# A change to a kernel

A Trainium2 kernel in raw Bass. Each change is traced through the code before it is run; then its result is given, and at the end why.

## The inputs

From the reference program:

~~~python
kernel_name = 'mk_adj_ffn_d2_adj_r2_c61b6f'
~~~

The reference program's inputs, by name, type and shape:

~~~text
x: float32 [128, 64, 128]
adj: float32 [128, 64, 64]
L0_gnn_epsilon: float32 []
L0_gnn_W1: float32 [128, 512]
L0_gnn_b1: float32 [512]
L0_gnn_rms_weight: float32 [512]
L0_gnn_W2: float32 [512, 128]
L0_gnn_b2: float32 [128]
L0_ffn_W1: float32 [128, 512]
L0_ffn_b1: float32 [512]
L0_ffn_Wg: float32 [512, 8]
L0_ffn_bg: float32 [8]
L0_ffn_Wd: float32 [8, 512, 128]
L0_ffn_bd: float32 [8, 128]
L1_gnn_W: float32 [128, 128]
L1_gnn_b: float32 [128]
L1_ffn_Wr: float32 [128, 8]
L1_ffn_br: float32 [8]
L1_ffn_W1: float32 [8, 128, 256]
L1_ffn_b1: float32 [8, 256]
L1_ffn_W2: float32 [8, 256, 128]
L1_ffn_b2: float32 [8, 128]
L1_ffn_gamma: float32 [128]
L1_ffn_beta: float32 [128]
~~~

## The kernel

This version passes the check below. Parts that the changes do not touch are left out, as marked.

~~~python
from contextlib import ExitStack
import concourse.bass as bass
from concourse import mybir
F32 = mybir.dt.float32
F16 = mybir.dt.float16
I32 = mybir.dt.int32
U32 = mybir.dt.uint32
ALU = mybir.AluOpType
ACT = mybir.ActivationFunctionType
AX = mybir.AxisListType
P = 128
GRAPHS, NODES, D = 128, 64, 128
HID = 512
EXPERTS = 8
FF = 256
TOKENS = GRAPHS * NODES
TILES = TOKENS // P
PER = 4
GROUPS = TILES // PER
WIDE = PER * P
CH = HID // P
# ... lines 22 to 30 left out
BATCHES = (TILES + EXPERTS + PER - 1) // PER
# ... lines 32 to 34 left out
REGION = EXPERTS * STRIDE + (BLOCKS - TILES) * P
class Group:
    LIMIT = GROUPS
    def __init__(self, i, off):
        self.i, self.off = i, off
        self.parity = off % 2
        self.half = i + off // 2
        self.n = i * 2 + off
    def plus(self, k):
        return type(self)(self.i, self.off + k)
    def live(self):
        return not isinstance(self.n, int) or 0 <= self.n < self.LIMIT
    def tile(self, t):
        return self.n * PER + t
class Batch(Group):
    LIMIT = BATCHES
def behind(g, t, k):
    return g.plus((t - k) // PER), (t - k) % PER
def reached(eng, sem, count):
    if not isinstance(count, int) or count > 0:
        eng.wait_ge(sem, count)
def over_groups(eng, body, lead, tail, kind=Group, ahead=1):
    pairs = (kind.LIMIT - lead - ahead) // 2
    for n in range(lead):
        body(kind(0, n))
    with eng.Fori(0, pairs) as i:
        body(kind(i, lead))
        body(kind(i, lead + 1))
    for n in range(lead + 2 * pairs, kind.LIMIT + tail):
        body(kind(0, n))
def build(nc, x_in, adj_in, eps_in, gw1_in, gb1_in, rms_in, gw2_in, gb2_in, fw1_in, fb1_in, wg_in,
# ... lines 66 to 70 left out
    def sem(name):
        return ctx.enter_context(nc.semaphore(name))
# ... lines 73 to 75 left out
        def take(self, *shape, dt=F32):
            n = 1
            for s in shape:
                n *= s
            words = n if dt == F32 else n // 2
            v = self.tensor[:, self.at:self.at + words]
            self.at += words
            if dt == F16:
                v = v.bitcast(F16)
            if len(shape) == 2:
                v = v.rearrange("p (a b) -> p a b", b=shape[1])
            if len(shape) == 3:
                v = v.rearrange("p (a b c) -> p a b c", b=shape[1], c=shape[2])
            return v
    with ctx:
        X = sb("X", [P, TILES, D])
        XN3 = sb("XN3", [P, TILES, D])
        ROWS_IN = nc.dram_tensor("rows_in", (REGION, D), F32)
        ROWS_OUT = nc.dram_tensor("rows_out", (BLOCKS * P, D), F32)
        ADJH = sb("ADJH", [P, TILES, P], F16)
        ADJL = sb("ADJL", [P, TILES, P], F16)
        GW1 = [sb(f"GW1{s}", [P, HID], F16) for s in "HL"]
        GW2 = [sb(f"GW2{s}", [P, CH, D], F16) for s in "HL"]
        FW1 = [sb(f"FW1{s}", [P, HID], F16) for s in "HL"]
# ... lines 100 to 105 left out
        assert PIECES == GROUPS and PIECE == 2 * FF == WIDE
        EBIAS = sb("EBIAS", [P, FF + D], F16)
        CHOSEN = sb("CHOSEN", [P, TILES, 2 * TOPK], F16)
        ROWS = dict(gb1=HID, gb2=D, nb=D, bd=EXPERTS * D)
        row_at, n_rows = {}, 0
        for k, n in ROWS.items():
            row_at[k] = n_rows
            n_rows += n
        BROW = sb("BROW", [2, n_rows], F16)
        ROWS_A = row_at["nb"]
# ... lines 116 to 118 left out
        IDENT = sb("IDENT", [P, P])
# ... lines 120 to 128 left out
        POS = sb("POS", [P, TILES], U32)
        PROB = sb("PROB", [P, TILES])
# ... lines 131 to 136 left out
        RMSW = sb("RMSW", [P, HID])
# ... lines 138 to 144 left out
        DEG = sb("DEG", [P, TILES])
        DIS = sb("DIS", [P, TILES])
        MEANT = sb("MEANT", [P, GRAPHS])
        IDX = sb("IDX", [P, 2 * TOPK, TILES], I32)
        TABLE = IDX[:].rearrange("p a b -> p (a b)").rearrange("p (k b) -> p k b", b=P)
        IDENT16 = sb("IDENT16", [P, P], F16)
        WTOP = sb("WTOP", [P, TILES, 2 * TOPK])
        SLOT3 = sb("SLOT3", [P, 2 * TOPK * PIECE])
        WORK = sb("WORK", [P, WORK_WORDS])
        PS = ctx.enter_context(nc.psum_tensor("PS", [P, 8, 512], F32))
        S_EXP = XN3[:, :, :].rearrange("p a b -> p (a b)").rearrange("p (j w) -> p j w", w=PIECE)
        near = Carve(X[:, :, :].rearrange("p a b -> p (a b)")[:, 3 * WIDE:])
        S_GW1 = near.take(HID)
        S_GW2 = near.take(CH, D)
        late = Carve(SLOT3[:])
        S_FW1 = late.take(HID)
        S_WG = late.take(CH, EXPERTS)
        S_NW = late.take(D)
        S_EB = late.take(FF + D)
        WORK_A = WORK_WORDS - 3 * WIDE
        a = Carve(WORK[:, WORK_A:])
        A_ADJ = [a.take(PER, P) for _ in range(2)]
# ... lines 167 to 172 stand in the diff
        A_GL = [a2.take(WIDE, dt=F16) for _ in range(2)]
        A_SS = [a2.take(1) for _ in range(2)]
        A_SE = [a2.take(1) for _ in range(2)]
        A_RS = [a2.take(1) for _ in range(2)]
        A_STATS = [a2.take(PER, 6) for _ in range(2)]
        A_MV = [a2.take(PER, 2) for _ in range(2)]
        A_VE = [a2.take(PER) for _ in range(2)]
# ... lines 180 to 194 stand in the diff
        B_XH = b.take(WIDE, dt=F16)
        B_XL = b.take(WIDE, dt=F16)
        B_H = b.take(CH, WIDE)
        LOGITS = b.take(TILES, EXPERTS)
        LOGIT_MAX = b.take(PER, 1)
        FIRST = b.take(PER, 1)
        MARK = b.take(PER, EXPERTS)
        PLACE = b.take(PER, EXPERTS)
# ... lines 203 to 209 left out
        PLACES = b.take(TILES)
        T_MOVE = b.take(EXPERTS)
        T_OVER = b.take(TILES, EXPERTS)
        T_PLACE = b.take(TILES)
        ZERO = b.take(D)
        PROB_MAX = b.take(TILES, 1)
        PROB_Z = b.take(TILES, EXPERTS)
        PROB_E = b.take(TILES, EXPERTS)
        PROB_SUM = b.take(TILES, 1)
# ... lines 219 to 225 left out
        assert s_x.at <= TILES * D
# ... lines 227 to 241 left out
        C_DIS = c.take(TILES)
# ... lines 243 to 263 left out
        R_FIRST, R_SECOND = r.take(1), r.take(1)
        R_NUMBERS = r.take(4)
        R_DIAG = r.take(4, P)
        R_ONEHOT = r.take(TOPK, P)
        assert 2048 + d.at + r.at <= WORK_WORDS
        w_near, w_late = sem("weights_near"), sem("weights_late")
        w_experts_l0, w_experts_l1 = sem("weights_experts_l0"), sem("weights_experts_l1")
        const_done, pool_step, row_scale = sem("constants_done"), sem("pool_step"), sem("row_scale_ready")
        buffers_clear = sem("buffers_clear")
# ... lines 273 to 278 stand in the diff
            "offd", "deg", "dis",
# ... lines 280 to 286 stand in the diff
            "h", "gelu", "logitsT", "logitsT_out", "logits", "lg", "step", "onehot", "rank", "pos")}
        zeroed, scattered, cleared = sem("B_zeroed"), sem("B_scattered"), sem("B_cleared")
        T = {k: sem("T_" + k) for k in ("ends", "tails", "step", "numbers", "rows", "table", "places", "z", "exp", "prob")}
        S = {k: sem("S_" + k) for k in (
            "xT", "xT_hi", "xT_lo", "h", "gelu", "h_hi", "h_lo", "y", "out")}
        s_rows = [sem("S_rows_even"), sem("S_rows_odd")]
        s_weights = [sem(f"S_weights_{t}") for t in range(PER)]
        s_store = [sem("S_store_even"), sem("S_store_odd")]
        gathered = [sem("C_gathered_even"), sem("C_gathered_odd")]
        C = {k: sem("C_" + k) for k in (
            "x2", "mv", "veps", "rstd", "nb", "xn", "xT", "xT_hi", "xT_lo",
            "dis", "h", "h_hi", "h_lo", "y", "x3")}
        E = {k: sem("E_" + k) for k in (
            "mv", "veps", "rstd", "nb", "xn", "xT", "xT_hi", "xT_lo", "mean", "means")}
        R = {k: sem("R_" + k) for k in (
            "logits", "z", "exp", "step", "weights", "loads",
            "diagonal", "rows", "go")}
        fetched = [sem(f"D_fetched_{t}") for t in range(PER)]
        DD = {k: sem("D_" + k) for k in (
# ... lines 306 to 323 left out
        def _(sp):
            sp.wait_ge(buffers_clear, 2)
            def a_load(g):
                reached(sp, load[g.parity], g.half * 48)
                reached(sp, A["adjT"], g.n - 1)
                reached(sp, A["offd"], g.n - 1)
                if isinstance(g.n, int) and g.n == 2:
                    sp.wait_ge(prep_done, 3)
                sp.dma_start(X[:, bass.ds(g.n * PER, PER), :], x_view[:, bass.ds(g.n * PER, PER), :]).then_inc(load[g.parity], 16)
                for half in range(2):
                    s = slice(half * NODES, (half + 1) * NODES)
                    sp.dma_start(A_ADJ[g.parity][s, :, s], adj_view[half, :, bass.ds(g.n * PER, PER), :]).then_inc(load[g.parity], 16)
                if isinstance(g.n, int) and g.n == 2:
                    late_weights()
                if isinstance(g.n, int) and g.n == 3:
                    l1_expert_weights()
            def late_weights():
                sp.wait_ge(buffers_clear, 3)
                for dst, src in ((S_FW1, fw1_in), (S_WG, wg_in.rearrange("(c p) e -> p c e", p=P)), (S_NW, nw_in),
# ... lines 343 to 347 left out
                    sp.dma_start(dst, src).then_inc(w_late, 16)
                for name, src in (("nb", nb_in), ("bd", bd_in.rearrange("e d -> (e d)"))):
                    at = row_at[name] - ROWS_A
                    sp.dma_start(S_ROWB[:, at:at + ROWS[name]], src.partition_broadcast(2)).then_inc(w_late, 16)
                for c in range(CH):
                    sp.dma_start(S_EXP[:, 0:EXPERTS, c * D:(c + 1) * D],
                                 wd_in.rearrange("e (c p) d -> c p e d", p=P)[c]).then_inc(w_experts_l0, 16)
            def l1_expert_weights():
                sp.dma_start(S_EXP[:, L1_PIECE:, 0:FF], ew1_in.rearrange("e d f -> d e f")).then_inc(w_experts_l1, 16)
# ... lines 357 to 363 stand in the diff
            sp.wait_ge(T["tails"], 1)
            ends = nc.values_load_multi_w_load_instructions(
                ENDS[0:1, :], engines=[mybir.EngineType.SP], min_val=0, max_val=REGION - P,
                skip_runtime_bounds_check_because="clamped where it is written")[1]
            for e in range(EXPERTS):
                sp.dma_start(ROWS_IN[bass.ds(ends[e], P), :], ZERO).then_inc(cleared, 16)
            sp.wait_ge(cleared, (EXPERTS + 1) * 16)
            sp.wait_ge(scattered, TILES * 16)
            sp.wait_ge(T["table"], 1)
# ... lines 373 to 378 left out
            def s_load(q):
                rows = block_numbers(q, 1, REGION // P - 1)
                reached(sp, S["xT"], q.n - 1)
                for t in range(PER):
                    sp.dma_start(S_X[q.parity][:, t], block_rows(ROWS_IN, rows[t])).then_inc(s_rows[q.parity], 16)
            def s_fetch(q):
                experts = block_numbers(q, 0, EXPERTS - 1)
                for t in range(PER):
                    reached(sp, S["y"], q.tile(t) - 3)
                    sp.dma_start(S_W[t], WEXP[:, bass.ds(experts[t], 1), :].rearrange("p a b -> p (a b)")).then_inc(s_weights[t], 16)
            saved = ROWS_OUT.rearrange("(b p) d -> p b d", p=P)
            def s_save(q):
                sp.wait_ge(S["out"], q.n + 1)
                sp.dma_start(saved[:, bass.ds(q.n * PER, PER), :], S_Y[q.parity]).then_inc(s_store[q.parity], 16)
# ... lines 393 to 401 left out
            over_groups(sp, s_body, 3, 1, Batch, 2)
            sp.wait_ge(R["go"], 1)
            def d_body(g):
                if g.live():
                    experts = [experts_of(g.tile(0), PER, k, mybir.EngineType.SP) for k in range(FETCHED)]
                    for t in range(PER):
                        reached(sp, DD["y"], g.tile(t) - 3)
                        for k in range(FETCHED):
                            sp.dma_start(SLOT[t][:, k], expert_weights(experts[k][t])).then_inc(fetched[t], 16)
                dn = g.plus(-3)
                if dn.live():
                    sp.wait_ge(DD["out"], dn.n + 1)
                    sp.dma_start(out_view[:, bass.ds(dn.n * PER, PER), :], D_O[dn.parity]).then_inc(store[dn.parity], 16)
            over_groups(sp, d_body, 4, 3)
            for j in range(2):
                sp.wait_ge(store[j], GROUPS // 2 * 16)
        @block.gpsimd
        def _(pool):
# ... lines 420 to 422 left out
            nc.gpsimd.memset(IDENT[:], 0.0).then_inc(pool_step, 1)
# ... lines 424 to 428 left out
            nc.gpsimd.affine_select(out=IDENT[:], in_=IDENT[:], compare_op=ALU.not_equal, fill=1.0, base=0,
# ... lines 430 to 448 left out
            def power(dst, src, ready, at, s_out, k):
                pool.wait_ge(ready, at)
                nc.gpsimd.tensor_tensor(dst, src, NEGH[:, 0:k], ALU.pow).then_inc(s_out, 1)
# ... lines 452 to 459 left out
            def a_xlo(g):
# ... lines 461 to 464 left out
                nc.gpsimd.tensor_tensor(A_XL[j], A_XN[j], A_XH[j], ALU.subtract).then_inc(A["xn_lo"], 1)
# ... lines 466 to 468 left out
            def a_body(g):
                for t in range(PER):
                    if g.live():
                        n = g.tile(t)
                        power(A_RS[t % 2], A_SE[t % 2], A["seps"], n + 1, A["rs"], 1)
                    if t == 0 and g.plus(1).live():
                        a_xlo(g.plus(1))
                        a_offd(g.plus(1))
                    if t == 2 and g.plus(2).live():
                        a_rstd(g.plus(2))
                    if t == 3 and g.plus(1).live():
                        a_deg(g.plus(1))
                    if isinstance(g.n, int) and g.n == GROUPS and t == 0:
                        ln_power(Group(0, 0), "B", B)
                    if t == 1 and g.plus(-1).live():
                        piece_lo_part(g.plus(-1))
            def piece_lo_part(g):
                pool.wait_ge(piece_scaled, g.n + 1)
                nc.gpsimd.tensor_tensor(WEXP[:, bass.ds(g.n, 1), PIECE:2 * PIECE], S_EXP[:, bass.ds(g.n, 1), :], WEXP[:, bass.ds(g.n, 1), 0:PIECE],
                                        ALU.subtract).then_inc(piece_lo, 1)
            a_offd(Group(0, 0))
            a_rstd(Group(0, 0))
            a_xlo(Group(0, 0))
            a_deg(Group(0, 0))
            a_rstd(Group(0, 1))
            over_groups(pool, a_body, 2, 1)
# ... lines 495 to 500 left out
            for n in range(1, 3):
                ln_power(Group(0, n), "B", B)
            for n in range(GROUPS + 2):
                g = Group(0, n)
# ... lines 505 to 517 left out
            for n in range(2):
                c_gather(Group(0, n))
            for n in range(-2, GROUPS + 3):
                g = Group(0, n)
# ... lines 522 to 547 left out
            over_groups(pool, d_body, 2, 0)
        @block.scalar
        def _(act):
# ... lines 551 to 556 left out
            def near_hi():
                act.wait_ge(w_near, NEAR)
                act.wait_ge(row_scale, 1)
                nc.scalar.activation(M_ROWA, S_ROWA, ACT.Copy, scale=ROWSCALE[:, 0:1]).then_inc(prep_hi, 1)
                for dst, src in ((GW1[0][:], S_GW1), (GW2[0][:], S_GW2)):
                    nc.scalar.activation(dst, src, ACT.Copy, scale=SCALE).then_inc(prep_hi, 1)
            def late_hi():
                act.wait_ge(w_late, LATE)
                nc.scalar.activation(FW1[0][:], S_FW1, ACT.Copy, scale=SCALE).then_inc(prep_hi, 1)
            def late_rows_hi():
                nc.scalar.activation(M_ROWB, S_ROWB, ACT.Copy, scale=ROWSCALE[:, 0:1]).then_inc(prep_hi, 1)
                nc.scalar.activation(EBIAS[:], S_EB, ACT.Copy, scale=SCALE).then_inc(prep_hi, 1)
            def piece(g):
# ... lines 570 to 572 left out
                nc.scalar.activation(WEXP[:, bass.ds(g.n, 1), 0:PIECE], S_EXP[:, bass.ds(g.n, 1), :], ACT.Copy, scale=SCALE)
                nc.scalar.activation(S_EXP[:, bass.ds(g.n, 1), :], S_EXP[:, bass.ds(g.n, 1), :], ACT.Copy, scale=SCALE).then_inc(piece_scaled, 1)
            def adj_hi(g):
                act.wait_ge(A["adjT"], g.n + 1)
                nc.scalar.activation(ADJH[:, bass.ds(g.n * PER, PER), :], PS[:, 0, :].rearrange("p (a b) -> p a b", b=P), ACT.Copy).then_inc(A["adj_hi"], 1)
            def xn_hi(g):
                act.wait_ge(A["xn"], g.n + 1)
                reached(act, A["agg"], g.n - 1)
                nc.scalar.activation(A_XH[g.parity], A_XN[g.parity], ACT.Copy).then_inc(A["xn_hi"], 1)
            def agg_hi(g):
                act.wait_ge(A["agg"], g.n + 1)
                reached(act, A["h"], g.tile(-4))
                nc.scalar.activation(A_GH[g.parity], PS[:, 1, :], ACT.Copy).then_inc(A["agg_hi"], 1)
            def a_body(g):
                for t in range(PER):
                    if g.live():
                        n = g.tile(t)
                        act.wait_ge(A["h"], n + 1)
                        reached(act, A["rs"], n - 1)
                        reached(act, A["sq"], n - 1)
                        nc.scalar.activation(A_JUNK[t % 2], PS[:, 2 + t % 2, :], ACT.Square, scale=UNSCALE * HID ** -0.5,
                                             accum_out=A_SS[t % 2]).then_inc(A["sq"], 1)
                    if t == 0 and g.plus(1).live():
                        adj_hi(g.plus(1))
                    g1, t1 = behind(g, t, 1)
# ... lines 598 to 606 stand in the diff
                        piece(g.plus(-1))
                    if g1.live():
                        n = g1.tile(t1)
                        act.wait_ge(A["norm"], n + 1)
                        nc.scalar.activation(A_H[t1], A_H[t1], ACT.Silu).then_inc(A["silu"], 1)
                    if t == 2 and g.plus(1).live():
                        agg_hi(g.plus(1))
                if isinstance(g.n, int) and g.n == GROUPS - 1:
                    late_hi()
            adj_hi(Group(0, 0))
            xn_hi(Group(0, 0))
            near_hi()
            agg_hi(Group(0, 0))
            over_groups(act, a_body, 2, 1)
            def ln_normalise(dst, src, k, at, sems):
                act.wait_ge(sems["nb"], at)
                for t in range(PER):
                    last = nc.scalar.activation(dst(t), src(t), ACT.Identity, bias=NORM[k]["nb"][:, t:t + 1], scale=NORM[k]["rs"][:, t:t + 1])
# ... lines 625 to 629 left out
            def b_x_hi(g):
                act.wait_ge(B["xT"], g.n + 1)
                reached(act, B["h"], g.n * CH)
                nc.scalar.activation(B_XH, PS[:, 4, :], ACT.Copy).then_inc(B["xT_hi"], 1)
# ... lines 634 to 637 left out
            def b_logits_out(g):
                act.wait_ge(B["logitsT"], g.n + 1)
                reached(act, B["logits"], g.n)
                nc.scalar.activation(B_LT, PS[0:EXPERTS, 1, :], ACT.Copy).then_inc(B["logitsT_out"], 1)
# ... lines 642 to 652 left out
            b_norm(Group(0, 0))
            late_rows_hi()
            b_norm(Group(0, 1))
            b_x_hi(Group(0, 0))
            b_norm(Group(0, 2))
            act.wait_ge(prep_done, 4)
            for c in range(CH):
                b_gelu(Group(0, 0), c)
            b_x_hi(Group(0, 1))
            for n in range(GROUPS):
                b_body(Group(0, n))
            act.wait_ge(T["z"], 1)
            nc.scalar.activation(PROB_E, PROB_Z, ACT.Exp).then_inc(T["exp"], 1)
            def s_x_hi(q):
                act.wait_ge(S["xT"], q.n + 1)
                reached(act, S["h"], (q.n - 1) * CH)
                nc.scalar.activation(S_XH[q.parity], PS[:, 0, :], ACT.Copy).then_inc(S["xT_hi"], 1)
            def s_gelu(q, c):
                act.wait_ge(S["h"], q.n * CH + c + 1)
                reached(act, S["h_lo"], q.n * CH - CH + c + 1)
# ... lines 673 to 675 left out
                nc.scalar.activation(S_HH[q.parity][:, c], S_H[:, c], ACT.Copy).then_inc(S["h_hi"], 1)
# ... lines 677 to 687 left out
            over_groups(act, s_body, 3, 0, Batch, 2)
# ... lines 689 to 691 left out
            def c_x_hi(g):
                act.wait_ge(C["xT"], g.n + 1)
                reached(act, C["h"], g.n)
                nc.scalar.activation(C_XH, PS[:, 0, :], ACT.Copy).then_inc(C["xT_hi"], 1)
            def c_h_hi(g):
# ... lines 697 to 699 left out
                for t in range(PER):
                    nc.scalar.activation(C_HH[g.parity][:, t], PS[:, 2 + 3 * g.parity, t * D:(t + 1) * D], ACT.Copy, scale=C_DIS[:, bass.ds(g.n * PER + t, 1)]).then_inc(C["h_hi"], 1)
# ... lines 702 to 704 left out
            def e_x_hi(g):
                act.wait_ge(E["xT"], g.n + 1)
                nc.scalar.activation(ADJH[:, bass.ds(g.n * PER, PER), :], PS[:, 1, :].rearrange("p (a b) -> p a b", b=P), ACT.Copy).then_inc(E["xT_hi"], 1)
# ... lines 708 to 718 left out
            for n in range(-1, GROUPS + 3):
                c_body(Group(0, n))
            for n, (dst, src) in enumerate(((R_E, R_Z), (R_E2, R_Z2), (R_EGAP, R_GAP))):
                act.wait_ge(R["z"], n + 1)
                nc.scalar.activation(dst, src, ACT.Exp).then_inc(R["exp"], 1)
# ... lines 724 to 744 left out
            over_groups(act, d_body, 4, 2)
        @block.vector
        def _(dve):
            def split_rows(dst, staged, masked):
                return nc.vector.scalar_tensor_tensor(dst, staged, SCALE, masked, ALU.mult, ALU.subtract)
            def near_lo():
                dve.wait_ge(w_near, NEAR)
                nc.vector.tensor_scalar(EPSI, IDENT[:], EPSC[:, 0:1], None, ALU.mult)
# ... lines 753 to 756 left out
                nc.vector.tensor_tensor(EPSL[:], EPSI, EPSH[:], ALU.subtract).then_inc(prep_done, 1)
                dve.wait_ge(prep_hi, 1)
                split_rows(BROW[:, 0:ROWS_A], S_ROWA, M_ROWA)
                for n, (dst, src) in enumerate(((GW1, S_GW1), (GW2, S_GW2))):
                    dve.wait_ge(prep_hi, n + 2)
                    nc.vector.scalar_tensor_tensor(dst[1][:], src, SCALE, dst[0][:], ALU.mult, ALU.subtract).then_inc(prep_done, 1)
            def late_lo():
                dve.wait_ge(prep_hi, 4)
                nc.vector.scalar_tensor_tensor(FW1[1][:], S_FW1, SCALE, FW1[0][:], ALU.mult, ALU.subtract)
# ... lines 766 to 768 left out
                nc.vector.scalar_tensor_tensor(NWT[1][:], PS[:, 0, 0:D], SCALE, NWT[0][:], ALU.mult, ALU.subtract)
                nc.vector.tensor_copy(FB1[:], PS[:, 0, D:D + CH]).then_inc(prep_done, 1)
            def late_rows_lo():
                dve.wait_ge(prep_hi, 5)
                split_rows(BROW[:, ROWS_A:], S_ROWB, M_ROWB)
                dve.wait_ge(prep_hi, 6)
                rows = slice(LO_ROW, LO_ROW + EXPERTS)
                nc.vector.scalar_tensor_tensor(EBIAS[rows, :], S_EB[rows, :], SCALE, EBIAS[rows, :], ALU.mult, ALU.subtract)
# ... lines 777 to 787 left out
            def normalise(dst, tiles, mv, rs, s_out):
                for t in range(PER):
                    last = nc.vector.tensor_scalar(dst(t), tiles(t), mv[:, t, 0:1], rs[:, t:t + 1], ALU.subtract, ALU.mult)
# ... lines 791 to 810 left out
            def a_adjlo(g):
                dve.wait_ge(A["adj_hi"], g.n + 1)
                s = bass.ds(g.n * PER, PER)
                nc.vector.tensor_tensor(ADJL[:, s, :], PS[:, 0, :].rearrange("p (a b) -> p a b", b=P), ADJH[:, s, :], ALU.subtract).then_inc(A["adj_lo"], 1)
            def a_agglo(g):
                dve.wait_ge(A["agg_hi"], g.n + 1)
                reached(dve, A["h"], g.tile(-4))
                nc.vector.tensor_tensor(A_GL[g.parity], PS[:, 1, :], A_GH[g.parity], ALU.subtract).then_inc(A["agg_lo"], 1)
            def a_body(g):
                up = g.plus(1)
                for t in range(PER):
                    g1, t1 = behind(g, t, 1)
                    g2, t2 = behind(g, t, 2)
                    if t == 0 and up.live():
                        a_xn(up)
# ... lines 826 to 832 stand in the diff
                        a_stats(g.plus(2))
                    if g.live():
                        dve.wait_ge(A["sq"], g.tile(t) + 1)
                        nc.vector.tensor_scalar(A_SE[t % 2], A_SS[t % 2], RMS_EPS, None, ALU.add).then_inc(A["seps"], 1)
                    if t == 3 and up.live():
                        a_agglo(up)
                    if t == 1 and up.live():
# ... lines 840 to 852 stand in the diff
                        ln_stats(g0, "B", B)
                    if isinstance(g.n, int) and g.n == GROUPS and t == 2:
                        ln_shift("B", 1, B)
                if isinstance(g.n, int) and g.n == GROUPS - 1:
                    late_lo()
            def a_out(g):
                dve.wait_ge(A["y"], g.tile(PER))
                s = bass.ds(g.n * PER, PER)
                nc.vector.scalar_tensor_tensor(X[:, s, :], PS[:, 6 + g.parity, :].rearrange("p (a b) -> p a b", b=D), UNSCALE, X[:, s, :],
                                               ALU.mult, ALU.add).then_inc(A["x1"], 1)
            g0 = Group(0, 0)
            a_stats(g0)
            dve.wait_ge(const_done, 1)
            nc.vector.tensor_scalar(HALVES[:, 0:1], LANE[:], float(NODES), None, ALU.is_lt)
            nc.vector.tensor_scalar(HALVES[:, 1:2], LANE[:], float(NODES), None, ALU.is_ge)
            nc.vector.tensor_scalar(ROWSCALE[:], IDENT[0:2, 1:2], SCALE, None, ALU.mult).then_inc(row_scale, 1)
            a_adjlo(g0)
            a_xn(g0)
            a_deg(g0)
# ... lines 872 to 878 stand in the diff
                ln_stats(g, "B", B)
            def b_xlo(g):
                dve.wait_ge(B["xT_hi"], g.n + 1)
                reached(dve, B["h"], g.n * CH)
                nc.vector.tensor_tensor(B_XL, PS[:, 4, :], B_XH, ALU.subtract).then_inc(B["xT_lo"], 1)
            wide = [P, PER, EXPERTS]
            STEPS = 6
            def b_step(g, k, ins):
                ins.then_inc(B["step"], 1)
# ... lines 888 to 931 left out
            for n in range(GROUPS + 2):
                b_body(Group(0, n))
# ... lines 934 to 942 left out
            table(nc.vector.tensor_tensor(T_COUNT, PS[:, 7, 0:EXPERTS], EXPERT_ROW[:], ALU.subtract))
# ... lines 944 to 956 left out
            table(nc.vector.tensor_tensor(T_NUMBERS[:, 1:2], T_NUMBERS[:, 1:2], T_BEFORE, ALU.subtract))
            for k in range(2):
                last = nc.vector.tensor_scalar(T_DIAG[:, k], IDENT[:], T_NUMBERS[:, k:k + 1], None, ALU.mult)
# ... lines 960 to 963 left out
            all_wide = [P, TILES, EXPERTS]
# ... lines 965 to 969 left out
            dve.wait_ge(scattered, TILES * 16)
            nc.vector.tensor_tensor(POS[:], PLACES, T_PLACE, ALU.add).then_inc(T["places"], 1)
            table(nc.vector.tensor_reduce(PROB_MAX[:, :, 0], LOGITS, AX.X, ALU.max))
            nc.vector.tensor_tensor(PROB_Z, LOGITS, PROB_MAX.broadcast_to(all_wide), ALU.subtract).then_inc(T["z"], 1)
# ... lines 974 to 976 left out
            def s_xlo(q):
                dve.wait_ge(S["xT_hi"], q.n + 1)
                reached(dve, S["h"], (q.n - 1) * CH)
                nc.vector.tensor_tensor(S_XL[q.parity], PS[:, 0, :], S_XH[q.parity], ALU.subtract).then_inc(S["xT_lo"], 1)
            def s_hlo(q, c):
                dve.wait_ge(S["h_hi"], q.n * CH + c + 1)
                nc.vector.tensor_tensor(S_HL[q.parity][:, c], S_H[:, c], S_HH[q.parity][:, c], ALU.subtract).then_inc(S["h_lo"], 1)
# ... lines 984 to 1001 left out
            over_groups(dve, s_body, 3, 0, Batch, 2)
# ... lines 1003 to 1013 left out
            def c_xlo(g):
                dve.wait_ge(C["xT_hi"], g.n + 1)
                reached(dve, C["h"], g.n)
                nc.vector.tensor_tensor(C_XL, PS[:, 0, :], C_XH, ALU.subtract).then_inc(C["xT_lo"], 1)
            def c_hlo(g):
                dve.wait_ge(C["h_hi"], g.n * PER + PER)
                reached(dve, C["y"], g.n - 1)
                for t in range(PER):
                    last = nc.vector.scalar_tensor_tensor(C_HL[g.parity][:, t], PS[:, 2 + 3 * g.parity, t * D:(t + 1) * D], C_DIS[:, bass.ds(g.n * PER + t, 1)], C_HH[g.parity][:, t], ALU.mult, ALU.subtract)
                last.then_inc(C["h_lo"], 1)
# ... lines 1024 to 1034 left out
            def e_xlo(g):
                dve.wait_ge(E["xT_hi"], g.n + 1)
                s = bass.ds(g.n * PER, PER)
                nc.vector.tensor_tensor(ADJL[:, s, :], PS[:, 1, :].rearrange("p (a b) -> p a b", b=P), ADJH[:, s, :], ALU.subtract).then_inc(E["xT_lo"], 1)
# ... lines 1039 to 1055 left out
            dve.wait_ge(A["dis"], GROUPS)
            nc.vector.tensor_scalar(C_DIS, DIS[:], UNSCALE, None, ALU.mult).then_inc(C["dis"], 1)
            for n in range(-2, GROUPS + 4):
                c_body(Group(0, n))
            dve.wait_ge(E["mean"], GROUPS)
# ... lines 1061 to 1066 left out
            def softmax(src, z, e, out, n, one):
                then(nc.vector.tensor_reduce(one[0], src, AX.X, ALU.max))
                nc.vector.tensor_scalar(z, src, one[0], None, ALU.subtract).then_inc(R["z"], 1)
# ... lines 1070 to 1086 left out
            nc.vector.tensor_tensor(R_GAP, R_TOP[:, 1:2], R_TOP[:, 0:1], ALU.subtract).then_inc(R["z"], 1)
            then(nc.vector.tensor_copy(R_NUMBERS[:, 0:2], R_TOPI[:, 0:2]))
            for q in range(TOPK):
                nc.vector.tensor_scalar(R_DIAG[:, q], IDENT[:], R_NUMBERS[:, q:q + 1], None, ALU.mult)
# ... lines 1091 to 1100 left out
            for q in range(TOPK):
                last = nc.vector.tensor_scalar(R_DIAG[:, TOPK + q], IDENT[:], R_NUMBERS[:, TOPK + q:TOPK + q + 1], None, ALU.mult)
# ... lines 1103 to 1117 left out
            def d_lo(g, t):
# ... lines 1119 to 1121 left out
                nc.vector.tensor_tensor(D_GL[t].rearrange("p a b c -> p (a b c)"), PS[:, 6 + t % 2, :],
                                        D_GH[t].rearrange("p a b c -> p (a b c)"), ALU.subtract).then_inc(DD["lo"], 1)
# ... lines 1124 to 1129 left out
                nc.vector.scalar_tensor_tensor(D_NB, NORM["D"]["mv"][:, :, 0], -1.0, NORM["D"]["rs"], ALU.mult, ALU.mult).then_inc(DD["nb"], 1)
# ... lines 1131 to 1133 left out
            def d_body(g):
                for t in range(PER):
                    g2, t2 = behind(g, t, 2)
                    a2, ta2 = behind(g, t, -2)
                    if t % 2 == 0 and a2.live():
                        experts = experts_of(a2.tile(ta2), 2, FETCHED, mybir.EngineType.DVE)
                    if g2.live():
                        d_weigh(g2, t2)
                    if a2.live():
                        d_copy(a2, ta2, experts[t % 2])
# ... lines 1144 to 1151 left out
            over_groups(dve, d_body, 2, 2)
        @block.tensor
        def _(pe):
            pe.wait_ge(const_done, 1)
            def product(dst, lhs, rhs, start=True, stop=True):
                nc.tensor.matmul(dst, lhs[0], rhs[0], start=start, stop=False)
                nc.tensor.matmul(dst, lhs[0], rhs[1], start=False, stop=False)
                return nc.tensor.matmul(dst, lhs[1], rhs[0], start=False, stop=stop)
            def a_transpose(g):
                pe.wait_ge(load[g.parity], g.half * 48 + 48)
                reached(pe, A["adj_lo"], g.n)
                for t in range(PER):
                    last = nc.tensor.transpose(PS[:, 0, t * P:(t + 1) * P], A_ADJ[g.parity][:, t], IDENT[:])
                last.then_inc(A["adjT"], 1)
            def a_aggregate(g):
# ... lines 1167 to 1170 left out
                for t in range(PER):
                    dst = PS[:, 1, t * P:(t + 1) * P]
                    lhs = (A_XH[j][:, t], A_XL[j][:, t])
                    at = bass.ds(g.n * PER + t, 1)
                    adj = (ADJH[:, at, :].rearrange("p a b -> p (a b)"), ADJL[:, at, :].rearrange("p a b -> p (a b)"))
                    product(dst, lhs, adj, stop=False)
                    last = product(dst, lhs, (EPSH[:], EPSL[:]), start=False)
                last.then_inc(A["agg"], 1)
            def late_transposes():
                pe.wait_ge(w_late, LATE)
                pe.wait_ge(A["adj_lo"], GROUPS)
                nc.tensor.transpose(PS[:, 0, 0:D], S_NW, IDENT[:])
                nc.tensor.transpose(PS[:, 0, D:D + CH], FB1R[:], IDENT[0:CH, 0:CH]).then_inc(transposed, 1)
# ... lines 1184 to 1191 stand in the diff
                        n = g.tile(t)
                        if t == 0:
                            pe.wait_ge(A["agg_lo"], g.n + 1)
                            if isinstance(g.n, int) and g.n == GROUPS - 1:
                                late_transposes()
                        reached(pe, A["norm"], n - 1)
                        dst = PS[:, 2 + t % 2, :]
                        s = slice(t * P, (t + 1) * P)
                        nc.tensor.matmul(dst, ONE2[:], brow("gb1", 0, HID), start=True, stop=False)
# ... lines 1201 to 1222 stand in the diff
            pe.wait_ge(prep_done, 1)
            a_aggregate(g0)
            pe.wait_ge(prep_done, 3)
            over_groups(pe, a_body, 2, 1)
            def four_transposes(bank, src, out_sem):
                for t in range(PER):
                    last = nc.tensor.transpose(PS[:, bank, t * P:(t + 1) * P], src(t), IDENT[:])
                last.then_inc(out_sem, 1)
# ... lines 1231 to 1234 left out
            def b_hidden(g, c):
# ... lines 1236 to 1238 left out
                product(PS[:, HIDDEN_BANK[c], :], (FW1[0][:, s], FW1[1][:, s]), (B_XH, B_XL)).then_inc(B["h"], 1)
# ... lines 1240 to 1245 left out
            def b_logits(g):
                pe.wait_ge(B["logitsT_out"], g.n + 1)
                reached(pe, B["lg"], g.n)
                for t in range(PER):
                    last = nc.tensor.transpose(PS[:, 2, t * EXPERTS:(t + 1) * EXPERTS], B_LT[:, t * P:(t + 1) * P], IDENT[0:EXPERTS, 0:EXPERTS])
# ... lines 1251 to 1260 left out
            def b_body(g):
                if g.live():
                    b_logits_transposed(g)
                if g.plus(1).live():
                    for c in range(CH):
                        b_hidden(g.plus(1), c)
                if g.live():
                    b_logits(g)
                if g.plus(2).live():
# ... lines 1270 to 1276 stand in the diff
            for c in range(CH):
                b_hidden(g0, c)
            b_transpose(g0.plus(1))
            for n in range(GROUPS + 1):
                b_body(Group(0, n))
            pe.wait_ge(B["pos"], GROUPS)
            nc.tensor.matmul(PS[:, 7, 0:EXPERTS], ONES16[:], ONEHOT[GROUPS % 2][:, 0], start=True, stop=True).then_inc(T["ends"], 1)
            pe.wait_ge(T["numbers"], 1)
            nc.tensor.matmul(PS[:, 6, 0:2 * P], ONES[:], T_DIAG.rearrange("p a b -> p (a b)"), start=True, stop=True).then_inc(T["rows"], 1)
# ... lines 1286 to 1289 left out
            def s_hidden(q, c):
# ... lines 1291 to 1293 left out
                product(PS[:, 1 + c, :], (FW1[0][:, s], FW1[1][:, s]), (S_XH[q.parity], S_XL[q.parity])).then_inc(S["h"], 1)
            def s_expert(q, t):
                pe.wait_ge(S["h_lo"], q.n * CH + CH)
# ... lines 1297 to 1302 left out
                for c in range(CH):
                    w = [S_W[t][:, i + c * D:i + (c + 1) * D] for i in (0, PIECE)]
                    last = product(y, (hh[:, c, s], hl[:, c, s]), w, start=False, stop=(c == CH - 1))
# ... lines 1306 to 1324 left out
            over_groups(pe, s_body, 3, 0, Batch, 2)
# ... lines 1326 to 1329 left out
            def c_hidden(g):
                pe.wait_ge(C["xT_lo"], g.n + 1)
                reached(pe, C["h_lo"], g.n - 1)
                for t in range(PER):
                    s = slice(t * P, (t + 1) * P)
                    dst = PS[:, 2 + 3 * g.parity, t * D:(t + 1) * D]
                    nc.tensor.matmul(dst, ONE2[:], brow("nb", 0, D), start=True, stop=False)
                    last = product(dst, (C_XH[:, s], C_XL[:, s]), (NWT[0][:], NWT[1][:]), start=False)
                last.then_inc(C["h"], 1)
            def c_neighbours(g):
                pe.wait_ge(C["h_lo"], g.n + 1)
                reached(pe, C["x3"], g.n - 1)
                for t in range(PER):
                    at = bass.ds(g.n * PER + t, 1)
                    adj = (ADJH[:, at, :].rearrange("p a b -> p (a b)"), ADJL[:, at, :].rearrange("p a b -> p (a b)"))
                    last = product(PS[:, 3 + 3 * g.parity, t * D:(t + 1) * D], adj, (C_HH[g.parity][:, t], C_HL[g.parity][:, t]))
# ... lines 1346 to 1363 left out
            for n in range(-1, GROUPS + 3):
                c_body(Group(0, n))
            pe.wait_ge(E["means"], 1)
            pe.wait_ge(E["xT_lo"], GROUPS)
# ... lines 1368 to 1371 left out
            for q in range(TOPK):
                nc.tensor.transpose(PS[:, 3, q * P:(q + 1) * P], R_ONEHOT[:, q], IDENT[:])
# ... lines 1374 to 1377 left out
            def biases(dst, n, at, start=True):
                pick = CHOSEN[:, bass.ds(n, 1), :].rearrange("p a b -> p (a b)").unsqueeze(2).broadcast_to([P, 2 * TOPK, NODES])
                nc.tensor.matmul(dst, EBIAS[:, at:at + P], pick, start=start, stop=False)
            def d_hidden(g, t):
# ... lines 1382 to 1388 left out
                for k in range(2 * TOPK):
                    graph = slice(k // TOPK * NODES, (k // TOPK + 1) * NODES)
                    x = (ADJH[:, at, graph].rearrange("p a b -> p (a b)"), ADJL[:, at, graph].rearrange("p a b -> p (a b)"))
                    for c in range(FCH):
                        w = [SLOT[t][:, k, i + c * P:i + (c + 1) * P] for i in W1_AT]
                        last = product(PS[:, t % 2, (c * 2 * TOPK + k) * NODES:(c * 2 * TOPK + k + 1) * NODES], w, x, start=False, stop=(k == 2 * TOPK - 1 and c == FCH - 1))
                last.then_inc(DD["h"], 1)
            def d_out_product(g, t):
# ... lines 1397 to 1400 left out
                for k in range(2 * TOPK):
                    for c in range(FCH):
                        w = [SLOT[t][:, k, i + c * D:i + (c + 1) * D] for i in W2_AT]
                        last = product(PS[:, 2 + t % 2, k * NODES:(k + 1) * NODES], w, (D_GH[t][:, c, k], D_GL[t][:, c, k]), start=False, stop=(k == 2 * TOPK - 1 and c == FCH - 1))
                last.then_inc(DD["y"], 1)
            def d_sum(g, t):
# ... lines 1407 to 1411 left out
                dst = PS[:, 4 + g.parity, t * D:(t + 1) * D]
                nc.tensor.matmul(dst, ADJH[:, at, :].rearrange("p a b -> p (a b)"), IDENT16[:], start=True, stop=False)
                nc.tensor.matmul(dst, ADJL[:, at, :].rearrange("p a b -> p (a b)"), IDENT16[:], start=False, stop=False)
                nc.tensor.matmul(dst, D_WEIGHTED[t % 2][:, 0].rearrange("p b n -> p (b n)"), IDENT[:], start=False, stop=False)
                nc.tensor.matmul(dst, D_WEIGHTED[t % 2][:, 1].rearrange("p b n -> p (b n)"), IDENT[:], start=False, stop=True).then_inc(DD["sum"], 1)
            def d_body(g):
                for t in range(PER):
                    g2, t2 = behind(g, t, 2)
                    g3, t3 = behind(g, t, 3)
                    if g2.live():
                        d_out_product(g2, t2)
                    if g.live():
                        d_hidden(g, t)
                    if g3.live():
                        d_sum(g3, t3)
            over_groups(pe, d_body, 2, 1)
# ... lines 1428 to 1444 left out
~~~

## The check

Each version is built for the chip and then run in the instruction-level simulator with its race detector on. The run must end, and the outputs must be finite and agree with the reference within bounds. A version can fail by a data race, a semaphore race, a deadlock, NaN or inf, wrong values, a read of memory that it has not written, or a refusal by the build. The simulator fills memory that was never written with NaN and refuses most reads of bytes that still belong to an earlier tile.

## Change 1, to the kernel above

~~~diff
--- before.py
+++ after.py
@@ -167,6 +167,7 @@
         A_OFF = a.take(PER, P)
         a2 = Carve(WORK[:, 0:WORK_A])
         A_XN = [a2.take(PER, D) for _ in range(2)]
+        A_TURNED = [a2.take(2 * CH, P, dt=F16) for _ in range(PER)]
         A_XH = [a2.take(PER, D, dt=F16) for _ in range(2)]
         A_XL = [a2.take(PER, D, dt=F16) for _ in range(2)]
         A_GH = [a2.take(WIDE, dt=F16) for _ in range(2)]
@@ -180,15 +181,14 @@
         A_RSTD = [a2.take(PER) for _ in range(2)]
         hidden_at = a2.at
         A_H = [a2.take(HID) for _ in range(4)]
-        A_HH = [a2.take(CH, P, dt=F16) for _ in range(2)]
-        A_HL = [a2.take(CH, P, dt=F16) for _ in range(2)]
+        A_HALVES = [a2.take(2, HID, dt=F16) for _ in range(2)]
         A_JUNK = [a2.take(HID, dt=F16) for _ in range(2)]
         rows = Carve(WORK[:, hidden_at:])
         S_ROWA = rows.take(ROWS_A)[0:2, :]
         M_ROWA = rows.take(ROWS_A, dt=F16)[0:2, :]
         EPSI = rows.take(P)
         S_ROWB = a2.take(n_rows - ROWS_A)[0:2, :]
-        M_ROWB = a2.take(n_rows - ROWS_A, dt=F16)[0:2, :]
+        M_ROWB = late.take(n_rows - ROWS_A, dt=F16)[0:2, :]
         assert a2.at <= WORK_A
         b = Carve(WORK[:, :])
         NORM = {"B": dict(st=b.take(PER, 6), mv=b.take(PER, 2), ve=b.take(PER), rs=b.take(PER), nb=b.take(PER))}
@@ -273,6 +273,7 @@
         prep_hi, prep_done, transposed = sem("weights_hi_ready"), sem("weights_ready"), sem("weights_transposed")
         piece_scaled, piece_lo = sem("piece_scaled"), sem("piece_lo_ready")
         load = [sem("load_even"), sem("load_odd")]
+        turned = [sem(f"A_turned_{t}") for t in range(PER)]
         store = [sem("store_even"), sem("store_odd")]
         A = {k: sem("A_" + k) for k in (
             "mv", "veps", "rstd", "xn", "xn_hi", "xn_lo",
@@ -280,7 +281,7 @@
             "adjT", "adj_hi", "adj_lo",
             "agg", "agg_hi", "agg_lo",
             "h", "sq", "seps", "rs", "norm",
-            "silu", "hT", "hT_hi", "hT_lo",
+            "silu", "h_hi", "h_lo",
             "y", "x1")}
         B = {k: sem("B_" + k) for k in (
             "mv", "veps", "rstd", "nb", "xn", "xT", "xT_hi", "xT_lo",
@@ -357,7 +358,22 @@
                 for c in range(FCH):
                     sp.dma_start(S_EXP[:, L1_PIECE:, FF + c * D:FF + (c + 1) * D],
                                  ew2_in.rearrange("e (c p) d -> c p e d", p=P)[c]).then_inc(w_experts_l1, 16)
-            over_groups(sp, a_load, 4, 0)
+            def a_turn(g, t):
+                n = g.tile(t)
+                sp.wait_ge(A["h_lo"], n + 1)
+                reached(sp, A["y"], n - 3)
+                sp.dma_start(A_TURNED[t], A_HALVES[t % 2].rearrange("p a b -> p (a b)"), transpose=True).then_inc(turned[t], 16)
+            def a_body(g):
+                for t in range(PER):
+                    g2, t2 = behind(g, t, 2)
+                    if g2.live():
+                        a_turn(g2, t2)
+                    if t == 1 and g.plus(3).live():
+                        a_load(g.plus(3))
+            for n in range(3):
+                a_load(Group(0, n))
+            for n in range(GROUPS + 1):
+                a_body(Group(0, n))
             sp.wait_ge(zeroed, 1)
             spare = BLOCKS - TILES
             sp.dma_start(ROWS_IN[EXPERTS * STRIDE:, :].rearrange("(k p) d -> p k d", p=P), ZERO.unsqueeze(1).broadcast_to([P, spare, D])).then_inc(cleared, 16)
@@ -598,9 +614,10 @@
                     g2, t2 = behind(g, t, 2)
                     if g2.live():
                         n = g2.tile(t2)
-                        act.wait_ge(A["hT"], n + 1)
-                        reached(act, A["y"], n - 1)
-                        nc.scalar.activation(A_HH[t2 % 2], PS[:, 4 + t2 % 2, :].rearrange("p (a b) -> p a b", b=P), ACT.Copy).then_inc(A["hT_hi"], 1)
+                        act.wait_ge(A["silu"], n + 1)
+                        before, tb = behind(g2, t2, 2)
+                        reached(act, turned[tb], before.n * 16 + 16)
+                        nc.scalar.activation(A_HALVES[t2 % 2][:, 0], A_H[t2], ACT.Copy).then_inc(A["h_hi"], 1)
                     if t == 0 and g.plus(1).live():
                         xn_hi(g.plus(1))
                     if t == 1 and g.plus(-1).live():
@@ -826,7 +843,7 @@
                     if g1.live():
                         n = g1.tile(t1)
                         dve.wait_ge(A["rs"], n + 1)
-                        reached(dve, A["hT"], n - 3)
+                        reached(dve, A["h_lo"], n - 3)
                         nc.vector.scalar_tensor_tensor(A_H[t1], PS[:, 2 + t1 % 2, :], A_RS[t1 % 2][:, 0:1], RMSW[:],
                                                        ALU.mult, ALU.mult).then_inc(A["norm"], 1)
                     if t == 2 and g.plus(2).live():
@@ -840,13 +857,12 @@
                         a_adjlo(up)
                     if g2.live():
                         n = g2.tile(t2)
-                        dve.wait_ge(A["hT_hi"], n + 1)
-                        reached(dve, A["y"], n - 1)
-                        nc.vector.tensor_tensor(A_HL[t2 % 2], PS[:, 4 + t2 % 2, :].rearrange("p (a b) -> p a b", b=P), A_HH[t2 % 2], ALU.subtract).then_inc(A["hT_lo"], 1)
+                        dve.wait_ge(A["h_hi"], n + 1)
+                        nc.vector.tensor_tensor(A_HALVES[t2 % 2][:, 1], A_H[t2], A_HALVES[t2 % 2][:, 0], ALU.subtract).then_inc(A["h_lo"], 1)
                     if t == 1 and up.live():
                         a_deg(up)
-                    if t == 3 and g.plus(-1).live():
-                        a_out(g.plus(-1))
+                    if t == 0 and g.plus(-2).live():
+                        a_out(g.plus(-2))
                     if isinstance(g.n, int) and g.n == GROUPS and t == 0:
                         dve.wait_ge(A["agg"], GROUPS)
                         dve.wait_ge(A["x1"], 1)
@@ -872,7 +888,7 @@
             near_lo()
             a_stats(g0.plus(1))
             a_agglo(g0)
-            over_groups(dve, a_body, 2, 1)
+            over_groups(dve, a_body, 2, 2)
             def b_stats(g):
                 dve.wait_ge(A["x1"], GROUPS)
                 reached(dve, B["xn"], g.n)
@@ -1184,8 +1200,7 @@
             def a_body(g):
                 up = g.plus(1)
                 for t in range(PER):
-                    g2, t2 = behind(g, t, 2)
-                    g3, t3 = behind(g, t, 3)
+                    g4, t4 = behind(g, t, 4)
                     if t == 2 and up.live():
                         a_aggregate(up)
                     if g.live():
@@ -1201,22 +1216,14 @@
                         product(dst, (A_GH[g.parity][:, s], A_GL[g.parity][:, s]), (GW1[0][:], GW1[1][:]), start=False).then_inc(A["h"], 1)
                     if t == 0 and up.live():
                         a_transpose(up)
-                    if g2.live():
-                        n = g2.tile(t2)
-                        pe.wait_ge(A["silu"], n + 1)
-                        reached(pe, A["hT_lo"], n - 1)
-                        for c in range(CH):
-                            last = nc.tensor.transpose(PS[:, 4 + t2 % 2, c * P:(c + 1) * P], A_H[t2][:, c * P:(c + 1) * P], IDENT[:])
-                        last.then_inc(A["hT"], 1)
-                    if g3.live():
-                        n = g3.tile(t3)
-                        pe.wait_ge(A["hT_lo"], n + 1)
-                        if t3 == 0:
-                            reached(pe, A["x1"], g3.n - 1)
-                        dst = PS[:, 6 + g3.parity, t3 * D:(t3 + 1) * D]
+                    if g4.live():
+                        pe.wait_ge(turned[t4], g4.n * 16 + 16)
+                        if t4 == 0:
+                            reached(pe, A["x1"], g4.n - 1)
+                        dst = PS[:, 6 + g4.parity, t4 * D:(t4 + 1) * D]
                         nc.tensor.matmul(dst, ONE2[:], brow("gb2", 0, D), start=True, stop=False)
                         for c in range(CH):
-                            last = product(dst, (A_HH[t3 % 2][:, c], A_HL[t3 % 2][:, c]), (GW2[0][:, c], GW2[1][:, c]), start=False, stop=(c == CH - 1))
+                            last = product(dst, (A_TURNED[t4][:, c], A_TURNED[t4][:, CH + c]), (GW2[0][:, c], GW2[1][:, c]), start=False, stop=(c == CH - 1))
                         last.then_inc(A["y"], 1)
             g0 = Group(0, 0)
             a_transpose(g0)
@@ -1270,7 +1277,7 @@
                     b_transpose(g.plus(2))
                 if g.plus(-1).live():
                     b_rank(g.plus(-1))
-            pe.wait_ge(A["hT_lo"], TILES)
+            pe.wait_ge(A["y"], TILES)
             b_transpose(g0)
             pe.wait_ge(prep_done, 4)
             pe.wait_ge(A["x1"], GROUPS)
~~~

### Trace

1. Hunks in order.
 - A_TURNED, four tiles of [P, 8, 128] fp16, is carved from WORK after A_XN.
 - A_HH and A_HL become A_HALVES, two slots of [P, 2, 512] fp16. M_ROWB moves from `a2` to `late` (SLOT3).
 - `turned[0..3]` is added. `hT, hT_hi, hT_lo` become `h_hi, h_lo`.
 - SP: `a_turn` and a fully unrolled `a_body` replace the looped `a_load`.
 - ACT: the high half is now cast from A_H in SBUF.
 - DVE: the guard on the norm write is now `h_lo`, the low half comes from A_H, `a_out` moves to t==0 of body g+2, and the tail becomes 2.
 - PE: the transposes into banks 4 and 5 go. The output product moves to lag 4 and reads A_TURNED. The wait before `b_transpose(g0)` becomes `A["y"], TILES`.

2. Space in WORK, in words. A_XN is 1024, A_TURNED 4*512 = 2048, and XH, XL, GH, GL are 512 each, giving 5120. The small tiles are 2+2+2+48+16+8+8 = 86, giving 5206. A_H 2048 gives 7254, A_HALVES 1024 gives 8278, A_JUNK 512 gives 8790, and S_ROWB 1152 gives 9942. The old total was 8470. WORK_WORDS must be at least 9942+1536 = 11478, and its value is left out, so this sum cannot be formed. Moving M_ROWB out saves 576 words, but nothing printed settles the limit.

3. Space in SLOT3. R_DIAG has 4 rows, and both `q` and `TOPK + q` index it for q in range(TOPK), which points to TOPK = 2. SLOT3 is then 2048 words. `late` holds 512+32+128+384 = 1056, plus 576 for M_ROWB, 1632 in all. It fits, and it shares no bytes with S_EB or S_FW1. M_ROWB is written by `late_rows_hi` and read by `split_rows` after `prep_hi` 5, as its names require.

4. Is the transposing DMA legal? It is issued from SP (HWDGE) with fp16 data, 128 partitions, an SBUF destination and no arithmetic, which matches the Trainium skill's DMA page on X-bar transposes. That page also asks for 32-byte SBUF alignment. A_TURNED starts at word 1024, byte 4096 of WORK, and steps by 2048 bytes, so it is aligned inside WORK. A_HALVES starts at word 7254, byte 29016, and 29016 mod 32 = 24. The page places the reordering on the write side and does not say whether the source must be aligned too. The base of WORK is also not printed. This stays as a build risk, not a demonstrated fault.

5. Layout. The source is [128 tokens, 1024], with the high half in columns 0..511 and the low half in 512..1023. The destination [128, 8, 128] receives block c as out[p, c, q] = in[q, c*128+p]. PE reads `A_TURNED[t4][:, c]` as high and `[:, CH + c]` as low, with hidden units on partitions and tokens free. That matches lhsT for `GW2[.][:, c]`. The split is still fp16(h) and h minus fp16(h).

6. A_HALVES reuse. For tile n ACT writes slot n%2, last read by turn n-2. It waits on `turned[tb]` at before.n*16+16. Tile 0 has before.n = -1, count 0, skipped. Tile 2 has before=(0,0), giving `turned[0]` ≥ 16. Tile 10 has before tile 8 = (2,0), giving 48. Tile 63 waits on tile 61 = (15,1), giving 256. DVE writes the low half only after `h_hi` n+1, which follows that same wait. Closed.

7. A_TURNED reuse and shared counts. Turn n waits for `A["y"]` ≥ n-3, so tile n-4 of the same slot has been consumed by PE. That PE product itself waited for the full 16 of tile n-4. So two DMAs are never in flight on one `turned[t]`, and no partial sum of increments can satisfy a wait. The Trainium skill's DMA page warns about exactly this sharing, and the y wait excludes it.

8. A_H reuse. Norm of tile n waits for `h_lo` ≥ n-3, so the low half of tile n-4 is done. Its own `h_hi` wait covers ACT's read, and ACT waited on `silu` n+1 before that. PE no longer reads A_H, so the removed `hT` wait leaves no reader uncovered.

9. PE product. `behind(g,t,4)` gives (g-1, t). Body 0 has none. Body 1 handles tiles 0..3, and body 16 handles 60..63. Tail 1 reaches 16. In the loop g.n runs 2..13, so g4.n ≥ 1.
 Banks 6 and 7: at t4==0 of group k the wait is `x1` ≥ k-1, so group k-2 of the same parity has been evacuated. `a_out(k)` waits for y ≥ 4k+4, and PE then works in the other bank.

10. DVE tail. The range is 0..17, and `a_out(15)` runs in body 17. In body 16 t==0 `a_out(14)` precedes the `x1` ≥ 1 wait. In body 17 g1 and g2 are groups 16, not live. `b_stats` still waits for `x1` ≥ GROUPS.

11. Could SP close a cycle? Number steps s = 4n+t.
 - SP step s issues turn s-2, needing DVE's h_lo at step s and y of tile s-6 from PE step s-2.
 - SP step 4g+1 then loads g+3, needing `adjT` ≥ g+2 from PE step 4g, issued there ahead of that step's y product, and `offd` ≥ g+2 from Pool body g t=0.
 - PE step s waits on turned tile s-4, from SP step s-2. ACT step s waits on turned tile s-4, also SP step s-2.
 - DVE step 8 runs `a_out(0)`, needing y 4 from PE step 7, which needs turned tile 3 from SP step 5.
 - First trips: SP loads 0..2 first, and load 2 waits on `prep_done` 3, which `near_lo` supplies before DVE's loop. Load 3 goes at body 0 t=1, needing adjT 2 from PE step 0. Load 4 goes at SP step 5, needing adjT 3 from PE step 4.
 - Every dependence points to an earlier or equal step in an acyclic order. `a_stats(g+2)` at step 4g+2 uses a load issued at SP step 4g+1. No cycle appears.

12. Phase change. Stage B overlays WORK from word 0. B_XH, B_XL and B_H (44 to about 2604) now lie over A_XN and A_TURNED. ACT writes B_XH after `B["xT"]`, which PE issues after `A["y"]` ≥ TILES, so A_TURNED has been fully read. NORM B lies in words 0..43, over A_XN, guarded by `A["agg"]` GROUPS. ZERO's memset and its guard are left out, so nothing is asserted there. Bank 4 has no stage A reader left.

13. Transpose streams. Only SP is shown issuing a transposing DMA, so the two-stream corruption has no second stream. The net of three more semaphores looks small against the 256 on the core, of which some are reserved.

14. Weighing. No ordering fault was found. The riskiest new access is the SBUF-to-SBUF transpose reusing A_HALVES and A_TURNED, closed by `reached(act, turned[tb], before.n * 16 + 16)` and `reached(sp, A["y"], n - 3)`. What remains is a build refusal, from WORK space or from the source's 24-byte offset. The forecast is a pass.

Verdict before the run: it passes the check (chance of passing: 75 in 100).

### Result

The version passed the check.

## Why change 1 passed

A near version failed with a data race:

~~~text
RaceCondition: Single-core race (core 0)
WRITE(WORK) without proper synchronization with prior op READ(WORK) which is PE instruction #1489, but this WRITE is only synchronized with PE instructions through #1486.
Prior Instruction I-8688 :  PE Matmult out=[dt.float32@PS_set+3584:[[4096, 128], [1, 128]]] in=[dt.float16@GW2L_set:[[512, 128], [1, 128]], dt.float16@WORK_set:[[23040, 128], [1, 128]]] start_tensor_calc=False stop_tensor_calc=False tile_size=(128, 128) tile_position=(0, 0) 
Current Instruction I-5414 : DVE BNStats wait:S[A_x1]>=1 out=[dt.float32@WORK_set:[[11520, 128], [1, 6]]] in=[dt.float32@X_set:[[8192, 128], [1, 128]]] 
~~~

From that version to this one:

~~~diff
--- before.py
+++ after.py
@@ -167,6 +167,6 @@
         A_OFF = a.take(PER, P)
         a2 = Carve(WORK[:, 0:WORK_A])
+        A_XN = [a2.take(PER, D) for _ in range(2)]
         A_TURNED = [a2.take(2 * CH, P, dt=F16) for _ in range(PER)]
-        A_XN = [a2.take(PER, D) for _ in range(2)]
         A_XH = [a2.take(PER, D, dt=F16) for _ in range(2)]
         A_XL = [a2.take(PER, D, dt=F16) for _ in range(2)]
~~~

The easiest place to break is the start of WORK. Stage B's `b = Carve(WORK[:, :])` puts NORM B in words 0..43. DVE's `ln_stats(g0, "B", B)` writes there in body GROUPS at t == 0, behind `dve.wait_ge(A["agg"], GROUPS)` and `dve.wait_ge(A["x1"], 1)`. The wait of `a_out(14)` just before it, for `A["y"]` at 60, covers tiles 0..59 only. In that body PE is still reading A_TURNED for tiles 60..63.

This version carves `A_XN` first, so words 0..1023 hold A_XN and A_TURNED starts at word 1024. A_XN feeds only the high and low halves consumed by the aggregation, so the `agg` wait covers it; `a_aggregate`'s own waits are left out.

The near version carved `A_TURNED` first. Its message shows a DVE BNStats write at the start of WORK against PE matmul I-8688, which reads the start of WORK with GW2L and writes PS at 3584 = 7*512, bank 7, column 0. That fits A_TURNED[0], c = 0, of an odd group, likely tile 60. Neither `agg` nor `x1` ≥ 1, nor the `y` ≥ 60 wait of `a_out(14)`, orders that read before the write. The deciding rule, from the checker's message, is that a write must be synchronized with every prior read of the same bytes by another engine.

The trace in hindsight. The forecast was right. Step 12 decided it: NORM B "over A_XN, guarded by `A["agg"]` GROUPS", though it did not trace why that wait suffices, and step 14 ranked the slot reuse as riskiest instead. Step 11 is false in one detail: "`a_stats(g+2)` at step 4g+2 uses a load issued at SP step 4g+1". That SP step issues load g+3; load g+2 goes at step 4g-3, or before the loop for g = 0. The order still holds. Step 10 is loose in one detail too: in body 17, `g1` and `g2` are group 16 only at the first steps (t = 0, and t = 0 and 1) and group 17 after; neither group is live, so its conclusion stands.
The message gives a WORK row of 11520 words, so step 2's 11478 fits with 42 spare. The pass settles the doubt about the build in steps 2 and 4; it says nothing of the source offset on a chip (not run). Step 3 inferred TOPK; steps 2 and 12 met left-out lines.

To carry over. When a new buffer is carved from memory that a later stage overlays, find the later stage's first write to those words and check that its waits cover the new buffer's last read, not just the former occupant's.
